# A change to a kernel

A Trainium2 kernel in raw Bass. Each change is traced through the code before it is run; then its result is given, and at the end why.

## The kernel

This version passes the check below. Parts that the changes do not touch are left out, as marked.

~~~python
import concourse.bass as bass
import numpy as np
from concourse import mybir
from contextlib import ExitStack
F32 = mybir.dt.float32
BF16 = mybir.dt.bfloat16
F16 = mybir.dt.float16
I32 = mybir.dt.int32
U32 = mybir.dt.uint32
ALU = mybir.AluOpType
ACT = mybir.ActivationFunctionType
AX = mybir.AxisListType
B, CH, IMG = 8, 3, 64
S, D = 256, 192
T = B * S
P = 128
NT = T // P
DC = D // 2
GP = 16
EMB = 64
# ... lines 21 to 31 left out
    def __init__(self, eng, sem, turn=None, each=0):
        self.eng, self.sem, self.n, self.turn, self.each = eng, sem, 0, turn, each
# ... lines 34 to 39 left out
class Core:
    def __init__(self, nc, ctx):
        self.nc, self.ctx, self.sems = nc, ctx, []
        self.h = self.sb("h", [P, NT, D], F32)
        self.ident = self.sb("ident", [P, P], F32)
# ... lines 45 to 52 left out
    def ps(self, name, shape, dt=F32, ctx=None):
        return (ctx or self.ctx).enter_context(self.nc.psum_tensor(name, shape, dt))
    def sem(self, name):
        self.sems.append(self.nc.alloc_semaphore(name))
        return self.sems[-1]
    def reuse_semaphores(self):
        self.nc.clear_and_free_semaphores(self.sems)
        self.sems = []
        self.nc.all_engine_barrier()
MATRICES = ("m0_w1", "m0_w2", "m1_w1", "m1_w2", "sh_w1", "sh_w2")
class Weigher:
    def __init__(self, c, a, tag, first, last, ctx):
        self.c, self.a, self.first, self.last = c, a, first, last
        self.pieces = [(m + down, e) for m in range(first, last, 2)
                       for e in range(a[MATRICES[m]].shape[0]) for down in range(2)]
        self.stage = c.sb(f"{tag}_stage", [P, 3, 2 * FF], F32, ctx)
        self.staged = [c.sem(f"{tag}_staged{b}") for b in range(3)]
        self.weighed, self.peaked, self.reduced = (c.sem(f"{tag}_{n}") for n in ("weighed", "peaked", "reduced"))
    def piece(self, n):
        m, e = self.pieces[n]
        src = self.a[MATRICES[m]][e]
        rows, width = src.shape
        return self.stage[0:rows, n % 3, 0:width], src, self.c.peaks[0:rows, m, e:e + 1]
    def load(self, sp):
        for n in range(len(self.pieces)):
            if n >= 3:
                sp.wait_ge(self.weighed, n - 2)
            dst, src, _ = self.piece(n)
            sp.dma_start(dst, src).then_inc(self.staged[n % 3], 16)
    def weigh(self, dve, n):
        src, _, out = self.piece(n)
        dve.wait_ge(self.staged[n % 3], 16 * (n // 3 + 1))
        self.c.nc.vector.tensor_reduce(out, src, AX.X, ALU.max, apply_absolute_value=True)\
            .then_inc(self.weighed, 1)
    def offer(self, dve):
        m = slice(self.first, self.last)
        dve.wait_ge(self.weighed, len(self.pieces))
        self.c.nc.vector.tensor_reduce(self.c.peak[:, m], self.c.peaks[:, m, :], AX.X, ALU.max)\
            .then_inc(self.peaked, 1)
    def reduce(self, pool):
        m = slice(self.first, self.last)
        pool.wait_ge(self.peaked, 1)
        pool.partition_all_reduce(self.c.scale[:, m], self.c.peak[:, m], P, bass.bass_isa.ReduceOp.max)\
            .then_inc(self.reduced, 1)
    def scales(self, dve, link):
        m, v = slice(self.first, self.last), self.c.nc.vector
        scale, unscale = self.c.scale[:, m], self.c.unscale[:, m]
        dve.wait_ge(self.reduced, 1)
        link(v.tensor_scalar(scale, scale, 2.0 ** -60, None, ALU.max))
        link(v.tensor_scalar(unscale.bitcast(I32), scale.bitcast(I32), 0x7F800000, None, ALU.bitwise_and))
        link(v.tensor_scalar(unscale, unscale, 2.0 ** -14, None, ALU.mult))
        link(v.reciprocal(scale, unscale))
def tokenise(c, a, scratch):
    nc = c.nc
    with ExitStack() as s:
        idx0 = c.sb("idx0", [P, 2, GP], I32, s)
        idx1 = c.sb("idx1", [P, 8], I32, s)
        idx2 = c.sb("idx2", [P, 2], I32, s)
        g0 = c.sb("g0", [P, 2, GP, B * CH], F32, s)
        g1 = c.sb("g1", [P, 8, B * 12], F32, s)
        g2 = c.sb("g2", [P, 2, B * 48], F32, s)
        r0 = c.sb("r0", [P, 2, B, GP * CH], F32, s)
        r1 = c.sb("r1", [P, B, 8 * 12], F32, s)
        r2 = c.sb("r2", [P, B, 2 * 48], F32, s)
        f0 = c.sb("f0", [48, B, 2, P], F32, s)
        f1 = c.sb("f1", [DC, B, P], F32, s)
        f2 = c.sb("f2", [DC, B, P], F32, s)
        w0 = c.sb("w0", [48, EMB], F32, s)
        w1 = c.sb("w1", [DC, 2, EMB], F32, s)
        w2 = c.sb("w2", [DC, 8, EMB], F32, s)
        wf = c.sb("wf", [EMB, 3, D], F32, s)
        zero = c.sb("zero", [P, D], F32, s)
        bl = c.sb("bl", [EMB, 3], F32, s)
        bfb = c.sb("bfb", [P, D], F32, s)
        up1 = c.sb("up1", [EMB, S], F32, s)
        up2 = c.sb("up2", [16, S], F32, s)
        o0 = c.sb("o0", [EMB, T], F32, s)
        o1 = c.sb("o1", [EMB, B * 64], F32, s)
        o2 = c.sb("o2", [EMB, B * 16], F32, s)
        z1 = c.sb("z1", [EMB, B, D], F32, s)
        z2 = c.sb("z2", [16, B, D], F32, s)
        pt = c.ps("pt", [P, 4, 512], F32, s)
        po = c.ps("po", [P, 4, 512], F32, s)
        loaded, indexed, gathered0, gathered1, gathered2 = (
            c.sem(n) for n in ("tok_loaded", "tok_indexed", "tok_gathered0", "tok_gathered1", "tok_gathered2"))
        ordered, zeroed, cleared = c.sem("tok_ordered"), c.sem("tok_zeroed"), c.sem("tok_cleared")
# ... lines 139 to 144 stand in the diff
            def _(sp):
                sp.dma_start(idx1[:], a["idx1"]).then_inc(indexed, 16)
                sp.dma_start(idx2[:], a["idx2"]).then_inc(indexed, 16)
                sp.dma_start(idx0[:], a["idx0"]).then_inc(indexed, 16)
                for dst, name in ((c.ident[:], "ident"), (w0[:], "W0"), (w1[:], "W1"), (w2[:], "W2"),
                                  (wf[:], "Wf"), (bl[:], "bl"), (bfb[:], "bf"), (up1[:], "up1"),
                                  (up2[:], "up2"), (c.identb[:], "identb"), (c.ident16[:], "ident16")):
                    sp.dma_start(dst, a[name]).then_inc(loaded, 16)
                sp.wait_ge(zeroed, 1)
                for name in ("xn", "h"):
                    sp.dma_start(scratch[name][T:T + 2 * P].rearrange("(c p) d -> p c d", p=P),
                                 zero[:].unsqueeze(1).to_broadcast([P, 2, D])).then_inc(cleared, 16)
                weigher.load(sp)
                sp.wait_ge(loaded, 16 * 11)
                sp.wait_ge(cleared, 32)
            @block.gpsimd
            def _(pool):
                pool.memset(zero[:], 0.0).then_inc(zeroed, 1)
                pool.wait_ge(indexed, 48)
                for j in range(8):
                    pool.indirect_dma_start(g1[:, j, :], None, a["p1"], bass.IndirectOffsetOnAxis(
                        ap=idx1[:, j:j + 1], axis=0)).then_inc(gathered1, 16)
                for j in range(2):
                    pool.indirect_dma_start(g2[:, j, :], None, a["p2"], bass.IndirectOffsetOnAxis(
                        ap=idx2[:, j:j + 1], axis=0)).then_inc(gathered2, 16)
# ... lines 170 to 176 stand in the diff
                pe.wait_ge(loaded, 16 * 11)
                pe.wait_ge(ordered, 1)
                for n in range(2):
                    for k in range(4):
                        b = 4 * n + k
                        last = nc.tensor.transpose(pt[0:DC, n, k * P:(k + 1) * P], r1[:, b, :], c.ident[:])
                    last.then_inc(turned, 1)
                pe.wait_ge(ordered, 2)
                for n in range(2):
                    for k in range(4):
                        b = 4 * n + k
                        last = nc.tensor.transpose(pt[0:DC, 2 + n, k * P:(k + 1) * P], r2[:, b, :], c.ident[:])
                    last.then_inc(turned, 1)
                pe.wait_ge(kept, 4)
                for j in range(2):
                    last = nc.tensor.matmul(po[0:EMB, 0, :], w1[:, j, :], f1[:, :, j * 64:(j + 1) * 64],
                                            start=(j == 0), stop=(j == 1))
                last.then_inc(summed, 1)
                for j in range(8):
                    last = nc.tensor.matmul(po[0:EMB, 1, 0:P], w2[:, j, :], f2[:, :, j * 16:(j + 1) * 16],
                                            start=(j == 0), stop=(j == 7))
                last.then_inc(summed, 1)
                pe.wait_ge(biased, 2)
                for b in range(B):
                    if b >= 2:
                        pe.wait_ge(biased, 2 + 2 * (b - 1))
                    k = 2 * (b % 2)
                    nc.tensor.matmul(pt[0:EMB, k, 0:D], o1[:, b * 64:(b + 1) * 64], wf[:, 1, :],
                                     start=True, stop=True).then_inc(summed, 1)
# ... lines 206 to 233 stand in the diff
                    act.wait_ge(turned, n + 1)
# ... lines 235 to 244 stand in the diff
                link(nc.vector.memset(c.peaks[:], 0.0))
                for n in range(8):
                    weigher.weigh(dve, n)
                dve.wait_ge(gathered1, 16 * 8)
                nc.vector.tensor_copy(r1[:].rearrange("p b (j f) -> p b j f", j=8),
                                      g1[:].rearrange("p j (b f) -> p b j f", b=B)).then_inc(ordered, 1)
                dve.wait_ge(gathered2, 16 * 2)
                nc.vector.tensor_copy(r2[:].rearrange("p b (j f) -> p b j f", j=2),
                                      g2[:].rearrange("p j (b f) -> p b j f", b=B)).then_inc(ordered, 1)
                dve.wait_ge(loaded, 16 * 11)
                dve.wait_ge(summed, 1)
                nc.vector.tensor_scalar(o1[:], po[0:EMB, 0, :], bl[:, 1:2], None, ALU.add).then_inc(biased, 1)
# ... lines 257 to 282 stand in the diff
    with ExitStack() as s:
        st = c.sb(f"{tag}_st", [P, NT, 6], F32, s)
        mv = c.sb(f"{tag}_mv", [P, NT, 2], F32, s)
        sd = c.sb(f"{tag}_sd", [P, NT], F32, s)
        rs = c.sb(f"{tag}_rs", [P, NT], F32, s)
        pt = c.ps(f"{tag}_pt", [DC, 4, 512], F32, s)
        chain, spread, rooted, normed, turned, kept = (
            c.sem(f"{tag}_{n}") for n in ("chain", "spread", "rooted", "normed", "turned", "kept"))
        with nc.Block() as block:
            @block.vector
            def _(dve):
                steps = Chain(dve, chain)
                for t in range(NT):
                    last = nc.vector.bn_stats(st[:, t, :], c.h[:, t, :])
                steps.link(last)
                for t in range(NT):
                    last = nc.vector.bn_aggr(mv[:, t, :], st[:, t, :])
                steps.link(last)
                nc.vector.tensor_scalar(rs[:], mv[:, :, 1], EPS, None, ALU.add).then_inc(spread, 1)
                dve.wait_ge(rooted, 1)
                steps.link(nc.vector.reciprocal(rs[:], sd[:]))
                for t in range(NT):
                    nc.vector.tensor_scalar(xn[:, t, :], c.h[:, t, :], mv[:, t, 0:1], rs[:, t:t + 1],
                                            ALU.subtract, ALU.mult).then_inc(normed, 1)
            @block.tensor
            def _(pe):
                for g in range(NT // 2):
                    pe.wait_ge(normed, 2 * g + 2)
                    if g >= 4:
                        pe.wait_ge(kept, g - 3)
                    for k in range(2):
                        for j in range(2):
                            last = nc.tensor.transpose(
                                pt[:, g % 4, k * S + j * P:k * S + (j + 1) * P],
                                xn[:, 2 * g + j, k * DC:(k + 1) * DC], c.ident[:])
                    last.then_inc(turned, 1)
            @block.scalar
            def _(act):
                beside.get("act", lambda eng: None)(act)
                act.wait_ge(spread, 1)
                act.activation(sd[:], rs[:], ACT.Sqrt).then_inc(rooted, 1)
                for g in range(NT // 2):
                    act.wait_ge(turned, g + 1)
                    act.activation(xnT[:, :, g * S:(g + 1) * S],
                                   pt[:, g % 4, :].rearrange("p (k t) -> p k t", k=2), ACT.Copy)\
                       .then_inc(kept, 1)
                act.wait_ge(kept, NT // 2)
            @block.gpsimd
            def _(pool):
                beside.get("pool", lambda eng: None)(pool)
            @block.sync
            def _(sp):
                beside.get("sync", lambda eng: None)(sp)
def attention0(c, a, scratch):
    nc = c.nc
    RMAX, RABS = bass.bass_isa.ReduceOp.max, bass.bass_isa.ReduceOp.absmax
    names = ("s_w", "s_wo", "i_w", "i_wo", "s_q", "s_k", "s_v", "f_q", "f_k", "f_v", "u_s", "s_s", "f_s", "ns_s",
             "i_s", "s_a", "i_a", "u_c", "s_c", "f_c", "u_y", "s_y", "f_y", "s_x", "i_x", "s_r", "i_r")
    with ExitStack() as s:
        xnT = c.sb("a0_xnT", [DC, 2, T], F32, s)
        vi = c.sb("a0_vi", [P, NT, D], BF16, s)
        wout = c.sb("a0_wout", [DC, 2, D], BF16, s)
        sc = c.sb("a0_sc", [P, len(names)], F32, s)
        top = c.sb("a0_top", [P, 8], F32, s)
        peak = c.sb("a0_peak", [P, 8], F32, s)
        col = {n: sc[:, i:i + 1] for i, n in enumerate(names)}
        def scale_of(link, v, true_max, scale):
            link(v.tensor_scalar(scale, true_max, 1e-8, 1.0 / QMAX, ALU.max, ALU.mult))
        with ExitStack() as s1:
            with ExitStack() as s2:
                xn = c.sb("a0_xn", [P, NT, D], F32, s2)
                layer_norm(c, "ln0", xnT, xn)
            win = c.sb("a0_win", [DC, 2, 3 * D], F32, s1)
            wof = c.sb("a0_wof", [DC, 2, D], F32, s1)
            qk = c.sb("a0_qk", [DC, 4, T], F32, s1)
            vf = c.sb("a0_vf", [P, NT, D], F32, s1)
            qki = c.sb("a0_qki", [DC, 4, T], BF16, s1)
            mx = c.sb("a0_mx", [P, 24], F32, s1)
            pq = c.ps("a0_pq", [P, 4, 512], F32, s1)
            loaded, chain, peaked, reduced, weighed, multiplied, kept, whole, rounded, stored, zeroed = (
                c.sem(f"a0p_{n}") for n in ("loaded", "chain", "peaked", "reduced", "weighed", "multiplied",
                                            "kept", "whole", "rounded", "stored", "zeroed"))
            weigher = Weigher(c, a, "a0w", 2, 6, s1)
            with nc.Block() as block:
                @block.sync
                def _(sp):
                    sp.dma_start(win[:], a["w_in"]).then_inc(loaded, 16)
                    sp.dma_start(wof[:], a["w_out"]).then_inc(loaded, 16)
                    weigher.load(sp)
# ... lines 372 to 377 left out
                def _(pool):
# ... lines 379 to 382 left out
                    weigher.reduce(pool)
                @block.tensor
                def _(pe):
                    pe.wait_ge(weighed, 1)
                    for g in range(24):
                        if g >= 4:
                            pe.wait_ge(kept, g - 3)
# ... lines 390 to 404 left out
                def _(act):
                    for g in range(24):
                        act.wait_ge(multiplied, g + 1)
                        if g < 16:
                            act.activation(qk[:, g // 4, (g % 4) * 512:(g % 4 + 1) * 512], pq[0:DC, g % 4, :],
                                           ACT.Copy).then_inc(kept, 1)
                        else:
                            t = 2 * (g - 16)
                            act.activation(vf[:, t:t + 2, :],
                                           pq[:, g % 4, 0:2 * D].rearrange("p (j d) -> p j d", j=2), ACT.Copy)\
                               .then_inc(kept, 1)
                @block.vector
                def _(dve):
# ... lines 418 to 435 left out
                    for g in range(24):
                        dve.wait_ge(kept, g + 1)
# ... lines 438 to 445 left out
                        if g < len(weigher.pieces):
                            weigher.weigh(dve, g)
# ... lines 448 to 463 left out
                    weigher.offer(dve)
                    weigher.scales(dve, link)
        with ExitStack() as s1:
# ... lines 467 to 470 left out
            half = c.sb("a0_half", [P, 1], F32, s1)
            ctx0 = c.sb("a0_ctx", [P, NT, D], F32, s1)
            with ExitStack() as s2:
# ... lines 474 to 508 left out
                with nc.Block() as block:
# ... lines 510 to 520 left out
                    def _(dve):
                        v = nc.vector
                        link = Chain(dve, chain).link
                        v.memset(half[:], HALF)
# ... lines 525 to 544 left out
                summed = (c.sem("a0s_summed0"), c.sem("a0s_summed1"))
                scored, folded, maxed, biased = (
                    c.sem(f"a0s_{n}") for n in ("scored", "folded", "maxed", "biased"))
# ... lines 548 to 551 left out
                with nc.Block() as block:
# ... lines 553 to 567 left out
                    def _(act):
                        scale = act.alloc_register("a0_scale")
                        act.reg_load(scale, col["s_s"][0:1, :].bitcast(I32))
                        def exps(i, n):
                            act.wait_ge(biased, i * 12 + n + 1)
                            act.wait_ge(summed[n % 2], i * 6 + n // 2)
# ... lines 574 to 578 left out
                            last.then_inc(summed[n % 2], 1)
# ... lines 580 to 587 left out
                        act.wait_ge(summed[0], 24)
                        act.wait_ge(summed[1], 24)
                    @block.vector
                    def _(dve):
# ... lines 592 to 605 left out
                        def negate(i, n):
                            g = bass.ds(i * 12 + n, 1)
                            dve.wait_ge(maxed, i * 12 + n + 1)
                            v.tensor_scalar(nbp[:, g], vmaxp[:, g], col["ns_s"], None, ALU.mult)\
                             .then_inc(biased, 1)
# ... lines 611 to 624 left out
            with ExitStack() as s2:
# ... lines 626 to 630 left out
                with ExitStack() as s3:
                    pr = c.ps("a0_pr", [NR * H, 2, 8, P], BF16, s3)
                    chain, peaked, reduced, scaled, logged, split, turned, kept, loaded = (
                        c.sem(f"a0r_{n}") for n in ("chain", "peaked", "reduced", "scaled", "logged", "split",
                                                    "turned", "kept", "loaded"))
                    with nc.Block() as block:
# ... lines 637 to 649 left out
                        def _(dve):
# ... lines 651 to 668 left out
                            for n in range(2):
                                dve.wait_ge(turned, n + 1)
                                v.tensor_copy(rows[:].rearrange("r b (t q) -> r (b t) q", t=2)[:, 8 * n:8 * n + 8, :],
                                              pr[:, n]).then_inc(kept, 1)
                        @block.tensor
                        def _(pe):
                            pe.wait_ge(split, 1)
                            for n in range(2):
# ... lines 677 to 681 left out
                                last.then_inc(turned, 1)
# ... lines 683 to 685 left out
                pt = c.ps("a0_pt", [P, 3, 2, 2, S], F32, s2)
# ... lines 687 to 692 left out
                with nc.Block() as block:
                    @block.tensor
                    def _(pe):
                        def shift(i, n):
                            j = n % 3
                            pe.wait_ge(raised[j], i * 4 + n // 3)
                            for k in range(2):
                                h = 2 * (n % 6) + k
                                row = rows[:, bass.ds(i * 2 + n // 6, 1), :].to_broadcast([NR * H, 2, S])
                                nc.tensor.matmul(pt[:, j, k], sel[:, h, :], row, start=True, stop=False)
                                for kt in range(2):
                                    for qt in range(2):
                                        last = nc.tensor.matmul(
                                            pt[:, j, k, kt, qt * P:(qt + 1) * P],
# ... lines 707 to 741 left out
                    def _(act):
                        def turn(i):
                            for n in range(12):
# ... lines 745 to 747 left out
                                act.activation(e[:, j], pt[:, j], ACT.Exp, scale=col["s_s"]).then_inc(raised[j], 1)
# ... lines 749 to 780 left out
            with ExitStack() as s2:
# ... lines 782 to 792 left out
                chain, peaked, reduced, rounded, turned, kept, multiplied, ykept, spread, rooted, rdone, back, added = (
                    c.sem(f"a0y_{n}") for n in ("chain", "peaked", "reduced", "rounded", "turned", "kept",
                                                "multiplied", "ykept", "spread", "rooted", "rdone", "back", "added"))
                with nc.Block() as block:
# ... lines 797 to 802 left out
                    def _(pe):
                        pe.wait_ge(rounded, 1)
                        for g in range(4):
                            if g >= 2:
                                pe.wait_ge(kept, g - 1)
# ... lines 808 to 812 left out
                            last.then_inc(turned, 1)
                        for g in range(4):
                            pe.wait_ge(kept, g + 1)
# ... lines 816 to 825 left out
                        for g in range(4):
                            if g >= 2:
                                pe.wait_ge(added, 4 * (g - 1))
# ... lines 829 to 835 left out
                    def _(act):
                        for g in range(4):
                            act.wait_ge(turned, g + 1)
                            act.activation(cT[:, :, g * 512:(g + 1) * 512],
                                           pb[0:DC, g % 2, :].rearrange("p (k t) -> p k t", k=2), ACT.Copy)\
                               .then_inc(kept, 1)
                        for b in range(8):
                            act.wait_ge(multiplied, b + 1)
                            act.activation(y[:, b % 2, (b // 2) * 512:(b // 2 + 1) * 512], py[:, b % 4, :],
                                           ACT.Copy).then_inc(ykept, 1)
# ... lines 846 to 848 left out
                    def _(dve):
# ... lines 850 to 896 left out
                        for t in range(NT):
                            dve.wait_ge(back, t // 4 + 1)
                            v.scalar_tensor_tensor(c.h[:, t, :], pb[:, (t // 4) % 2, (t % 4) * D:(t % 4 + 1) * D],
                                                   col["s_r"], c.h[:, t, :], ALU.mult, ALU.add).then_inc(added, 1)
                        dve.wait_ge(added, NT)
def experts(c, a, scratch, layer):
# ... lines 903 to 912 left out
    with ExitStack() as s:
# ... lines 914 to 936 left out
        ones_set, loaded = c.sem(f"{L}_ones_set"), c.sem(f"{L}_loaded")
# ... lines 938 to 990 left out
        with ExitStack() as s1:
# ... lines 992 to 1020 left out
            scored, chain, leveled, raised, chosen, placed, marked, listed, spread, turned, stored, hot, named = (
                c.sem(f"{L}r_{n}") for n in ("scored", "chain", "leveled", "raised", "chosen", "placed",
                                             "marked", "listed", "spread", "turned", "stored", "hot", "named"))
            def times(r0, r1):
                shape = [P, 2 * NT, r1 - r0, COLS]
                return (tvals[:, :, r0:r1, :], thot[:].unsqueeze(2).to_broadcast(shape),
                        vals[:, r0:r1, :].rearrange("p v m -> p m v").unsqueeze(3).to_broadcast(shape))
            with nc.Block() as block:
# ... lines 1029 to 1035 left out
                def _(pe):
# ... lines 1037 to 1055 left out
                    if layer:
                        pe.wait_ge(spread, 1)
                        for t in range(NT):
                            last = nc.tensor.transpose(pg[:, t // 4, (t % 4) * P:(t % 4 + 1) * P], gd[:, t, :],
                                                       c.ident[:])
                        last.then_inc(turned, 1)
# ... lines 1062 to 1080 left out
                def _(dve):
# ... lines 1082 to 1157 left out
                    if layer:
# ... lines 1159 to 1164 left out
                        dve.wait_ge(turned, 1)
# ... lines 1166 to 1177 left out
        with ExitStack() as s1:
# ... lines 1179 to 1193 left out
            with nc.Block() as block:
# ... lines 1195 to 1199 left out
                def _(pool):
                    def gather(m):
                        if m >= 2:
                            pool.wait_ge(xturned, m - 1)
                        for col in range(2):
                            pool.indirect_dma_start(xg[:, m % 2, col, :], None, xn_d, bass.IndirectOffsetOnAxis(
                                ap=token[:, 2 * m + col:2 * m + col + 1], axis=0)).then_inc(got[m % 2], 16)
                    def add(m):
# ... lines 1208 to 1210 left out
                        for col in range(2):
                            pool.indirect_dma_start(
                                h_d, bass.IndirectOffsetOnAxis(ap=token[:, 2 * m + col:2 * m + col + 1], axis=0),
# ... lines 1214 to 1225 left out
                def _(pe):
                    def turn_rows(i, u):
# ... lines 1228 to 1230 left out
                        for k in range(2):
                            for col in range(2):
                                last = nc.tensor.transpose(px[0:DC, k * TILE + col * P:k * TILE + (col + 1) * P],
                                                           xg[:, u, col, k * DC:(k + 1) * DC], c.ident[:])
# ... lines 1235 to 1360 left out
def shared_expert(c, a, xnT, gT):
# ... lines 1362 to 1366 left out
    with ExitStack() as s:
# ... lines 1368 to 1377 left out
        py = c.ps("sh_py", [P, 4, 512], F32, s)
        loaded = [c.sem(f"sh_loaded{i}") for i in range(3)]
        whigh, wlow, xhigh, xlow, united, upped, acted, hhigh, hlow, downed, added = (
            c.sem(f"sh_{n}") for n in ("whigh", "wlow", "xhigh", "xlow", "united", "upped", "acted", "hhigh",
                                       "hlow", "downed", "added"))
        matrices = ((stage[0:DC + 1, 0, :], w1, c.scale[0:DC + 1, 4:5]),
                    (stage[:, 1, 0:FC * D], w2, c.scale[:, 5:6]))
        with nc.Block() as block:
# ... lines 1386 to 1392 left out
            def _(pe):
# ... lines 1394 to 1407 left out
                def down(n):
                    pe.wait_ge(hlow, FC * (n + 1))
                    for j in range(4):
                        t = 4 * n + j
                        if t >= 4:
                            pe.wait_ge(added, t - 3)
# ... lines 1414 to 1429 left out
            def _(act):
# ... lines 1431 to 1434 left out
                def x_high(n):
                    tokens = slice(n * CHUNK, (n + 1) * CHUNK)
                    act.activation(xs[:, 0, :, tokens], xnT[:, :, tokens], ACT.Copy, scale=XS).then_inc(xhigh, 1)
# ... lines 1438 to 1450 left out
            def _(dve):
# ... lines 1452 to 1476 left out
                def add(n):
                    for t in range(4 * n, 4 * n + 4):
                        dve.wait_ge(downed, t + 1)
                        v.scalar_tensor_tensor(c.h[:, t, :], py[:, t % 4, 0:D], result_unit, c.h[:, t, :],
                                               ALU.mult, ALU.add).then_inc(added, 1)
# ... lines 1482 to 1500 left out
                dve.wait_ge(added, NT)
def attention1(c, a, scratch):
# ... lines 1503 to 1506 left out
    with ExitStack() as s:
# ... lines 1508 to 1511 left out
        with ExitStack() as s1:
            qs = c.sb("a1_qs", [KS + PARTS, H, T], BF16, s1)
            ks = c.sb("a1_ks", [KS + PARTS, H, T], BF16, s1)
            with ExitStack() as s2:
# ... lines 1516 to 1528 left out
                loaded, folded, wkept, oneset, multiplied, kept, split, chain, cleared = (
                    c.sem(f"a1p_{n}") for n in ("loaded", "folded", "wkept", "oneset", "multiplied", "kept",
                                                "split", "chain", "cleared"))
                stacked = [c.sem(f"a1p_stacked{m}") for m in range(4)]
                with nc.Block() as block:
                    @block.sync
                    def _(sp):
# ... lines 1536 to 1539 left out
                        for m in range(4):
                            sp.wait_ge(split, 2 * m + 2)
                            dst, half = (qs, ks)[m // 2], m % 2
                            for i in range(PARTS):
                                for j in range(PARTS):
                                    r = (i * PARTS + j) * HD1
                                    sp.dma_start(dst[r:r + HD1, :, half * 1024:(half + 1) * 1024],
# ... lines 1547 to 1558 left out
                    def _(pe):
# ... lines 1560 to 1574 left out
                        for g in range(12):
                            if g >= 4:
                                pe.wait_ge(kept, g - 3)
# ... lines 1578 to 1593 left out
                    def _(act):
                        for m in range(2):
                            act.wait_ge(folded, m + 1)
                            act.activation(wc[0:DC + m, m], pw[0:DC + m, m, 0:3 * DK]
                                           .rearrange("p (r d) -> p r d", r=3), ACT.Copy).then_inc(wkept, 1)
                        act.wait_ge(folded, 3)
                        act.activation(wo[0:DK, :], pq[0:DK, 0, 0:D], ACT.Copy).then_inc(wkept, 1)
                        for g in range(12):
                            act.wait_ge(multiplied, g + 1)
                            if g < 8:
                                if g >= 2:
                                    act.wait_ge(split, g - 1)
                                act.activation(qf[:, g % 2, :], pq[0:DK, g % 4, :], ACT.Copy).then_inc(kept, 1)
                            else:
                                t = 4 * (g - 8)
                                act.activation(vv[:, t:t + 4],
                                               pq[:, g % 4, 0:4 * DK].rearrange("p (t h d) -> p t h d", t=4, h=H),
                                               ACT.Copy).then_inc(kept, 1)
                        act.wait_ge(kept, 12)
                    @block.vector
                    def _(dve):
                        v = nc.vector
                        link = Chain(dve, chain).link
                        for g in range(8):
# ... lines 1618 to 1620 left out
                            dve.wait_ge(kept, g + 1)
# ... lines 1622 to 1626 left out
            with ExitStack() as s2:
# ... lines 1628 to 1691 left out
                with ExitStack() as s3:
                    pr = c.ps("a1_pr", [PARTS * H, 2, 8, P], BF16, s3)
                    chain, split, turned, kept, sent = (
                        c.sem(f"a1r_{n}") for n in ("chain", "split", "turned", "kept", "sent"))
                    with nc.Block() as block:
                        @block.vector
                        def _(dve):
# ... lines 1699 to 1704 left out
                            for n in range(2):
                                dve.wait_ge(turned, n + 1)
                                v.tensor_copy(rows[:, n * 1024:(n + 1) * 1024]
                                              .rearrange("r (t q) -> r t q", q=P), pr[:, n]).then_inc(kept, 1)
                        @block.tensor
                        def _(pe):
                            pe.wait_ge(split, 1)
                            for n in range(2):
# ... lines 1713 to 1717 left out
                                last.then_inc(turned, 1)
                        @block.sync
                        def _(sp):
                            sp.wait_ge(kept, 2)
# ... lines 1722 to 1732 left out
                scored, summed, inverted = (c.sem(f"a1c_{n}") for n in ("scored", "summed", "inverted"))
# ... lines 1734 to 1736 left out
                with nc.Block() as block:
# ... lines 1738 to 1781 left out
                    def _(act):
                        def turn(i):
                            for n in range(8):
# ... lines 1785 to 1791 left out
                                if j == 1:
                                    act.wait_ge(raised[1], i * 4 + n // 2 + 1)
                                    act.wait_ge(mixed[n % 4], i * 2 + n // 4)
                                    act.activation(hl[:, n % 4, 0], e[:, 1], ACT.Copy, scale=LIFT)\
# ... lines 1796 to 1800 left out
                    def _(dve):
# ... lines 1802 to 1810 left out
                        def take(i, m):
# ... lines 1812 to 1815 left out
                            v.tensor_reduce(vsum[:, j],
                                            src[:, :, 0:VW - 1].rearrange("p t (r d) -> p t d r", r=PARTS),
                                            AX.X, ALU.add).then_inc(summed, 1)
                            v.reciprocal(inv[:, j], src[:, :, VW - 1]).then_inc(inverted, 1)
                            dve.wait_ge(summed, i * 4 + m + 1)
# ... lines 1821 to 1838 left out
        with ExitStack() as s1:
            cT = c.sb("a1_cT", [DK + 1, T], F32, s1)
            pt = c.ps("a1_ptt", [P, 4, 512], F32, s1)
            py = c.ps("a1_py", [P, 4, 512], F32, s1)
            turned, kept, multiplied, added, oneset = (
                c.sem(f"a1o_{n}") for n in ("turned", "kept", "multiplied", "added", "oneset"))
            with nc.Block() as block:
# ... lines 1846 to 1849 left out
                def _(pe):
                    for g in range(4):
                        for j in range(4):
                            t = 4 * g + j
                            last = nc.tensor.transpose(pt[0:DK, g, j * P:(j + 1) * P],
                                                       cx[:, t].rearrange("p h d -> p (h d)"), c.ident[:])
                        last.then_inc(turned, 1)
                    pe.wait_ge(oneset, 1)
                    for t in range(NT):
                        pe.wait_ge(kept, t // 4 + 1)
                        if t >= 4:
                            pe.wait_ge(added, t - 3)
# ... lines 1862 to 1864 left out
                def _(act):
                    for g in range(4):
                        act.wait_ge(turned, g + 1)
                        act.activation(cT[0:DK, g * 512:(g + 1) * 512], pt[0:DK, g, :], ACT.Copy).then_inc(kept, 1)
                @block.vector
                def _(dve):
                    for t in range(NT):
                        dve.wait_ge(multiplied, t + 1)
                        nc.vector.tensor_tensor(c.h[:, t, :], py[:, t % 4, 0:D], c.h[:, t, :], ALU.add)\
                          .then_inc(added, 1)
                    dve.wait_ge(added, NT)
# ... lines 1876 to 1886 left out
def program(nc, a, out, upto=99, scratch=None):
    with ExitStack() as ctx:
# ... lines 1889 to 1893 left out
        if upto == -4:
            import copy
            with ExitStack() as s_:
                w_ = Weigher(c, a, "dbg", 2, 6, s_)
                q_ = c.sem("dbgc")
                with nc.Block() as block:
# ... lines 1900 to 1906 left out
                    def _(dve):
                        for n_ in range(len(w_.pieces)):
                            w_.weigh(dve, n_)
                        w_.offer(dve)
                        w_.scales(dve, Chain(dve, q_).link)
# ... lines 1912 to 1946 left out
def layout(i):
# ... lines 1948 to 1953 left out
    f["idx0"] = i["L0_tok_idx0"].reshape(2, P, GP).transpose(1, 0, 2)
# ... lines 1955 to 1957 left out
    f["W1"] = i["L0_tok_W1"].T.reshape(2, DC, EMB).transpose(1, 0, 2)
    f["W2"] = i["L0_tok_W2"].T.reshape(8, DC, EMB).transpose(1, 0, 2)
    f["Wf"] = i["L0_tok_Wf"].T.reshape(3, EMB, D).transpose(1, 0, 2)
    f["bl"] = np.stack([i["L0_tok_b0"], i["L0_tok_b1"], i["L0_tok_b2"]], 1)
    f["bf"] = np.broadcast_to(i["L0_tok_bf"], (P, D))
    f["up1"] = interpolation(64, S)
    f["up2"] = interpolation(16, S)
    f["ident"] = np.eye(P, dtype=np.float32)
# ... lines 1966 to 2015 left out
~~~

## The check

Each version is built for the chip and then run in the instruction-level simulator with its race detector on. The run must end, and the outputs must be finite and agree with the reference within bounds. A version can fail by a data race, a semaphore race, a deadlock, NaN or inf, wrong values, a read of memory that it has not written, or a refusal by the build. The simulator fills memory that was never written with NaN and refuses most reads of bytes that still belong to an earlier tile.

## Change 1, to the kernel above

~~~diff
--- before.py
+++ after.py
@@ -139,6 +139,7 @@
         turned, kept, summed, biased, fused, added = (
             c.sem(n) for n in ("tok_turned", "tok_kept", "tok_summed", "tok_biased", "tok_fused", "tok_added"))
         chain = c.sem("tok_chain")
+        gathered0 = (gathered0, c.sem("tok_gathered0b"))
         weigher = Weigher(c, a, "tokw", 0, 2, s)
         with nc.Block() as block:
             @block.sync
@@ -170,7 +171,7 @@
                 for half in range(2):
                     for j in range(GP):
                         pool.indirect_dma_start(g0[:, half, j, :], None, a["p0"], bass.IndirectOffsetOnAxis(
-                            ap=idx0[:, half, j:j + 1], axis=0)).then_inc(gathered0, 16)
+                            ap=idx0[:, half, j:j + 1], axis=0)).then_inc(gathered0[half], 16)
                 weigher.reduce(pool)
             @block.tensor
             def _(pe):
@@ -206,28 +207,29 @@
                     nc.tensor.matmul(pt[0:16, k + 1, 0:D], o2[:, b * 16:(b + 1) * 16], wf[:, 2, :],
                                      start=True, stop=True).then_inc(summed, 1)
                 pe.wait_ge(biased, 2 + 2 * B)
-                pe.wait_ge(ordered, 4)
-                for n in range(4):
-                    for k in range(4):
-                        b, half = 2 * n + k // 2, k % 2
-                        last = nc.tensor.transpose(pt[0:48, n, k * P:(k + 1) * P], r0[:, half, b, :], c.ident[:])
-                    last.then_inc(turned, 1)
-                for n in range(4):
-                    pe.wait_ge(kept, 5 + n)
-                    nc.tensor.matmul(po[0:EMB, n, :], w0[:], f0[:, 2 * n:2 * n + 2, :, :],
-                                     start=True, stop=True).then_inc(summed, 1)
-                for t in range(NT):
-                    b, half = t // 2, t % 2
-                    pe.wait_ge(biased, 2 + 2 * B + 1 + t // 4)
-                    if t >= 4:
-                        pe.wait_ge(added, t - 3)
-                    k = t % 4
-                    nc.tensor.matmul(pt[:, k, 0:D], o0[:, t * P:(t + 1) * P], wf[:, 0, :],
-                                     start=True, stop=False)
-                    nc.tensor.matmul(pt[:, k, 0:D], up1[:, half * P:(half + 1) * P], z1[:, b, :],
-                                     start=False, stop=False)
-                    nc.tensor.matmul(pt[:, k, 0:D], up2[:, half * P:(half + 1) * P], z2[:, b, :],
-                                     start=False, stop=True).then_inc(fused, 1)
+                for half in range(2):
+                    pe.wait_ge(ordered, 3 + half)
+                    for m in range(2):
+                        for k in range(4):
+                            last = nc.tensor.transpose(pt[0:48, m, k * P:(k + 1) * P], r0[:, half, 4 * m + k, :],
+                                                       c.ident[:])
+                        last.then_inc(turned, 1)
+                    for m in range(2):
+                        pe.wait_ge(kept, 5 + 2 * half + m)
+                        nc.tensor.matmul(po[0:EMB, 2 * half + m, :], w0[:], f0[:, 4 * m:4 * m + 4, half, :],
+                                         start=True, stop=True).then_inc(summed, 1)
+                    for b in range(B):
+                        t, n = 2 * b + half, half * B + b
+                        pe.wait_ge(biased, 2 + 2 * B + 2 * half + 1 + b // 4)
+                        if n >= 2:
+                            pe.wait_ge(added, n - 1)
+                        k = 2 + n % 2
+                        nc.tensor.matmul(pt[:, k, 0:D], o0[:, t * P:(t + 1) * P], wf[:, 0, :],
+                                         start=True, stop=False)
+                        nc.tensor.matmul(pt[:, k, 0:D], up1[:, half * P:(half + 1) * P], z1[:, b, :],
+                                         start=False, stop=False)
+                        nc.tensor.matmul(pt[:, k, 0:D], up2[:, half * P:(half + 1) * P], z2[:, b, :],
+                                         start=False, stop=True).then_inc(fused, 1)
             @block.scalar
             def _(act):
                 for n, dst in enumerate((f1[:, 0:4, :], f1[:, 4:8, :], f2[:, 0:4, :], f2[:, 4:8, :])):
@@ -235,10 +237,10 @@
                     act.activation(dst, pt[0:DC, n, :].rearrange("p (b t) -> p b t", b=4), ACT.Copy)\
                        .then_inc(kept, 1)
                 for n in range(4):
+                    half, m = n // 2, n % 2
                     act.wait_ge(turned, 5 + n)
-                    act.activation(f0[:, 2 * n:2 * n + 2, :, :],
-                                   pt[0:48, n, :].rearrange("p (b a t) -> p b a t", b=2, a=2), ACT.Copy)\
-                       .then_inc(kept, 1)
+                    act.activation(f0[:, 4 * m:4 * m + 4, half, :],
+                                   pt[0:48, m, :].rearrange("p (b t) -> p b t", b=4), ACT.Copy).then_inc(kept, 1)
             @block.vector
             def _(dve):
                 link = Chain(dve, chain).link
@@ -257,26 +259,30 @@
                 dve.wait_ge(summed, 2)
                 nc.vector.tensor_scalar(o2[:], po[0:EMB, 1, 0:P], bl[:, 2:3], None, ALU.add).then_inc(biased, 1)
                 for b in range(B):
-                    weigher.weigh(dve, 8 + b)
                     k = 2 * (b % 2)
                     dve.wait_ge(summed, 2 + 2 * b + 2)
                     nc.vector.tensor_copy(z1[:, b, :], pt[0:EMB, k, 0:D]).then_inc(biased, 1)
                     nc.vector.tensor_copy(z2[:, b, :], pt[0:16, k + 1, 0:D]).then_inc(biased, 1)
                 weigher.offer(dve)
                 weigher.scales(dve, link)
-                dve.wait_ge(gathered0, 16 * 32)
                 for half in range(2):
+                    dve.wait_ge(gathered0[half], 16 * GP)
                     nc.vector.tensor_copy(r0[:, half].rearrange("p b (j f) -> p b j f", j=GP),
-                                          g0[:, half].rearrange("p j (b f) -> p b j f", b=B))\
-                      .then_inc(ordered, 1)
-                for n in range(4):
-                    dve.wait_ge(summed, 2 + 2 * B + n + 1)
-                    nc.vector.tensor_scalar(o0[:, n * 512:(n + 1) * 512], po[0:EMB, n, :], bl[:, 0:1], None,
-                                            ALU.add).then_inc(biased, 1)
-                for t in range(NT):
-                    dve.wait_ge(fused, t + 1)
-                    nc.vector.tensor_tensor(c.h[:, t, :], pt[:, t % 4, 0:D], bfb[:], ALU.add)\
-                      .then_inc(added, 1)
+                                          g0[:, half].rearrange("p j (b f) -> p b j f", b=B)).then_inc(ordered, 1)
+                    for m in range(2):
+                        dve.wait_ge(summed, 2 + 2 * B + 2 * half + m + 1)
+                        nc.vector.tensor_scalar(
+                            o0[:].rearrange("e (b a t) -> e b a t", b=B, a=2)[:, 4 * m:4 * m + 4, half, :],
+                            po[0:EMB, 2 * half + m, :].rearrange("e (b t) -> e b t", b=4), bl[:, 0:1], None,
+                            ALU.add).then_inc(biased, 1)
+                    for b in range(B):
+                        dve.wait_ge(fused, half * B + b + 1)
+                        nc.vector.tensor_tensor(c.h[:, 2 * b + half, :], pt[:, 2 + b % 2, 0:D], bfb[:], ALU.add)\
+                          .then_inc(added, 1)
+                        if half == 0:
+                            weigher.weigh(dve, 8 + b)
+                weigher.offer(dve)
+                weigher.scales(dve, link)
                 dve.wait_ge(added, NT)
 def layer_norm(c, tag, xnT, xn, beside={}):
     nc = c.nc
~~~

### Trace

**Step 1. The hunks.**
- Hunk 1 (line 139) rebinds `gathered0` to a tuple of the old semaphore and a new one, `tok_gathered0b`.
- Hunk 2 (Pool) makes the 32 gathers into `g0` increment `gathered0[half]`.
- Hunk 3 (PE) recasts the level-0 work by half. Transposes go into `pt` banks 0 and 1, matmuls into `po` bank `2 * half + m`, fused sums into `pt` banks 2 and 3. The waits on `ordered`, `kept`, `biased` and `added` are renumbered.
- Hunk 4 (ACT) changes the evacuation of `pt` to bank `m`, into `f0[:, 4m:4m+4, half, :]`.
- Hunk 5 (DVE) drops `weigher.weigh(dve, 8 + b)` from the z loop, and splits `r0`, `o0` and `c.h` by half. It adds `weigh(8 + b)` inside half 0 and a second `offer`/`scales` after the halves.

**Step 2. The gather semaphore.** `gathered0 = (gathered0, c.sem("tok_gathered0b"))` runs before the Block, so the Pool and DVE bodies both see the tuple. Pool issues 16 gathers per half, each adding 16, so each semaphore ends at 256. DVE waits `gathered0[half], 16 * GP` = 256, the full total for that half. No partial count is accepted, and no other printed line uses the name as a single semaphore. The added semaphore is one of 256 on the core; the total in use here is not printed in full.

**Step 3. PE, half 0.** By `biased >= 18` DVE has evacuated all of z1 and z2, so `pt` banks 0 to 3 are free. PE waits `ordered, 3`: r1 gives 1, r2 gives 2, r0 half 0 gives 3. For m=0 four transposes of `r0[:, 0, 0..3, :]` ([128, 48]) fill `pt[0:48, 0, 0:512]`, and `turned` becomes 5. For m=1 the second bank is filled and `turned` becomes 6. ACT waits `turned, 5` and `turned, 6`, reads the same banks, and writes `f0[:, 0:4, 0, :]` and `f0[:, 4:8, 0, :]`; `kept` goes from 4 to 5 and 6. PE waits `kept, 5` and `kept, 6`. The moving operand is 4 by 128 = 512 columns, one bank of output. The shapes and counts agree.

**Step 4. PE, half 1 and the fused loop.** In half 1 `pt` banks 0 and 1 are rewritten after PE itself waited `kept >= 6`, so ACT has finished reading them. For n=0, t=0, the wait is `biased, 19` and the bank is 2. For n=2 it is `added, 1`, which frees bank 2. For n=8 (half 1, b=0) it is `added, 7`, bank 2, last used by n=6, whose add is the seventh. For n=15 it is `added, 14`, bank 3, last used by n=13. DVE reads `2 + b % 2`, which equals `2 + n % 2` because B=8 is even. `biased` for half 1 is `18 + 2 + 1 + b // 4`, 21 then 22, matching the third and fourth `o0` writes. These counts hold, provided DVE reaches this code.

**Step 5. DVE before the halves.** Does DVE reach it? The order on the DVE queue is: memset of `c.peaks`; `for n in range(8): weigher.weigh(dve, n)`; r1, r2, o1, o2; then eight trips of z copies. Next come the unchanged context lines `weigher.offer(dve)` and `weigher.scales(dve, link)`, and only after them `for half in range(2)`.

The first `offer` starts with `dve.wait_ge(self.weighed, len(self.pieces))`.

How large is `len(self.pieces)`? The Weigher is built with `first=0, last=2`, so `range(0, 2, 2)` yields m=0 alone, and each expert gives two pieces. The shape of `m0_w1` is not printed. But `weigh(dve, 8 + b)` with b=7 indexes `self.pieces[15]`, so the list has at least 16 entries in the passing version. That version calls `weigh` exactly for 0..15 before `offer`, and it passes, so 16 increments meet the wait and the length is 16.

**Step 6. The value of `weighed` at that wait.** The only line that increments it is `.then_inc(self.weighed, 1)` in `weigh`. After the removal from the z loop, `weigh` has run for n=0..7 when DVE arrives, giving 8. The remaining eight calls, `weigher.weigh(dve, 8 + b)` under `if half == 0`, stand later on the same DVE stream, behind the wait for 16. The DVE queue is strict FIFO in the Trainium skill's PSUM page, and the wait is on that engine's own stream, so those increments cannot be issued first.

Can another engine raise `weighed`? SP only waits on it: `sp.wait_ge(self.weighed, n - 2)`. Pool's `reduce` waits `peaked, 1`, which only `offer` increments. The wait needs 16 and stays at 8.

**Step 7. The other engines at the stall.**
- SP: loading piece n needs `weighed >= n - 2`. With 8, piece 10 is issued and piece 11 waits for 9, so SP stops there.
- PE: `biased` reaches 18, since all z copies come before `offer`. It then waits `ordered, 3`, which DVE never supplies.
- ACT: waits `turned, 5`, which PE never supplies.
- Pool: finishes the gathers, then waits `peaked, 1`.

All five engines are held, with no event left to release any.

**Step 8. Anything met before the stall.** On DVE, everything up to the first `offer` is the old code minus the eight weighings. The z copies still wait `summed, 2 + 2 * b + 2`, the same values as before. Weighings 0..7 read stage slot `n % 3` after `staged[n % 3]` reaches `16 * (n // 3 + 1)`, and SP refills a slot only after the weighing that used it; pieces 8, 9 and 10 land in slots 2, 0 and 1 after weighings 5, 6 and 7. On PE, ACT and Pool the only new thing that executes is the split gather count. No race is found there.

**Step 9. Build legality.** `o0[:].rearrange("e (b a t) -> e b a t", b=B, a=2)[:, 4m:4m+4, half, :]` gives [64, 4, 128] against a PSUM view of [64, 4, 128], fp32. `f0[:, 4m:4m+4, half, :]` is [48, 4, 128]. The operands start at partition 0 and keep partitions in dim 0. Nothing looks refused by shape or engine.

**Step 10. Weighing.** The second `offer`/`scales` pair would also repeat the scaling, with `reduce` called only once on Pool, but that code is unreachable. The fault met on every schedule is the first `offer`: it demands 16 weighings when 8 have been issued, and the other 8 stand behind it on the same engine. The forecast is a deadlock.

Verdict before the run: it deadlocks (chance of passing: 2 in 100).

### Result

The version deadlocked.

~~~text
DeadlockException: Deadlock detected!
simulate(): machine quiescent with 50 timeline(s) still parked — deadlock:
  core 0 I-231: parked on SemWait { wait: SyncWait { sync_type: semaphore, id: 120, ant_name: Some("tokw_peaked"), wait_mode: sem_ge_imm, wait_value: Some(1), wait_reg: None }, receive_overhead_ns: 35 }
  core 0 I-289: parked on SemWait { wait: SyncWait { sync_type: semaphore, id: 105, ant_name: Some("tok_ordered"), wait_mode: sem_ge_imm, wait_value: Some(3), wait_reg: None }, receive_overhead_ns: 29 }
  core 0 I-403: parked on SemWait { wait: SyncWait { sync_type: semaphore, id: 108, ant_name: Some("tok_turned"), wait_mode: sem_ge_imm, wait_value: Some(5), wait_reg: None }, receive_overhead_ns: 8 }
~~~

## Trying a fix

Steps 5 and 6 found it. In the three lines shown of 50, Pool's `tokw_peaked` 1, PE's `tok_ordered` 3 and ACT's `tok_turned` 5 all await DVE, held at the first `offer`. The repair leaves only the pair after all 16 weighings, keeping the move.

~~~diff
--- before.py
+++ after.py
@@ -264,6 +264,4 @@
                     nc.vector.tensor_copy(z1[:, b, :], pt[0:EMB, k, 0:D]).then_inc(biased, 1)
                     nc.vector.tensor_copy(z2[:, b, :], pt[0:16, k + 1, 0:D]).then_inc(biased, 1)
-                weigher.offer(dve)
-                weigher.scales(dve, link)
                 for half in range(2):
                     dve.wait_ge(gathered0[half], 16 * GP)
~~~

Without the early pair, DVE enters half 0 and gives `ordered` 3. Weighings 8 to 15 then lift `weighed` to 16 before the remaining `offer`, and Pool reduces once. The new risk is the half-by-half code, which never ran: its bank reuse and the counts of `kept`, `biased`, `summed` and `added` agree when recounted. SP can refill each stage slot as the weighings proceed. A hidden second fault is possible but unlikely. Chance of passing: 91 in 100.

The patched version passed the check.

The run confirms that the program ends with one `offer`/`scales` pair after all 16 weighings, and that its counts and outputs pass; the patched version was not run on a chip. The patch cures the fault and keeps every part of the change. No run tested the other hunks alone.

## Why change 1 failed

The rule is in the code: a counted wait cannot be met by increments that are issued later on the waiting engine's own stream. The Trainium skill's PSUM page calls that queue strict FIFO, and its page on hangs lists unsatisfiable waits, so a chip would hang too (not run). Before the change, the z loop made weighings 8 to 15 ahead of the `offer`, and that protected it.

The trace in hindsight. Steps 5 and 6 decided it, and they hold. Step 7 named the three waits that the message prints. Step 5 inferred the length 16 although the shape of `m0_w1` is not printed; the passing kernel's calls support that. The patched version settles the doubts of steps 2 to 4 and 9 for the simulator: it keeps the split gathers, the bank rotation, the renumbered counts and the operands. The doubled `offer`/`scales` of step 10 is gone there, because only the later pair remains.

To carry over. When work that feeds a counted wait is moved later on one engine's stream, check that the wait moved with it: count the increments issued before each copy of the wait, including copies left in the diff's context lines.
